# A change to a kernel

A Trainium2 kernel in raw Bass. Each change is traced through the code before it is run; then its result is given, and at the end why.

## The inputs

The reference program's inputs, by name, type and shape:

~~~text
x: float32 [4, 1024, 256]
ctx_1024: float32 [4, 77, 256]
L0_xattn_Wq: float32 [256, 1024]
L0_xattn_bq: float32 [1024]
L0_xattn_Wk: float32 [256, 1024]
L0_xattn_bk: float32 [1024]
L0_xattn_Wv: float32 [256, 1024]
L0_xattn_bv: float32 [1024]
L0_xattn_Wo: float32 [1024, 256]
L0_xattn_bo: float32 [256]
L0_xattn_gamma: float32 [256]
L0_xattn_beta: float32 [256]
L0_ffn_Wg: float32 [256, 32]
L0_ffn_W1: float32 [32, 256, 128]
L0_ffn_W2: float32 [32, 128, 256]
L0_ffn_W3: float32 [32, 256, 128]
L0_ffn_Ws1: float32 [256, 256]
L0_ffn_Ws2: float32 [256, 256]
L0_ffn_Ws3: float32 [256, 256]
~~~

## The kernel

This version passes the check below. Parts that the changes do not touch are left out, as marked.

~~~python
from contextlib import ExitStack
import concourse.bass as bass
from concourse import mybir
F32 = mybir.dt.float32
BF16 = mybir.dt.bfloat16
U8 = mybir.dt.uint8
I32 = mybir.dt.int32
U32 = mybir.dt.uint32
ALU = mybir.AluOpType
ACT = mybir.ActivationFunctionType
AX = mybir.AxisListType.X
P = 128
BANK = 512
# ... lines 14 to 16 left out
def attention_moe_kernel(nc, x, ctx, Wq, bq, Wk, bk, Wv, bv, Wo, bo, gamma, beta,
                         Wg, W1, W2, W3, Ws1, Ws2, Ws3, out):
    B, S, D = x.shape
    SK = ctx.shape[1]
    HD = Wq.shape[1]
    DH = 64
    NH = HD // DH
    E, _, H = W1.shape
    HS = Ws1.shape[1]
    TOPK = 4
    EPS_LN, EPS_ATT = 1e-5, 1e-3
    T = B * S
    KC = D // P
    HP = HD // P
    HK = NH * SK
    CK = (HK + P - 1) // P
    HKP = CK * P
    BK = B * SK
    HB = BANK // SK
    SB = -(-NH // HB)
    TG = 4
    GT = TG * P
    NT = T // P
    NG = NT // TG
    CAP = 4 * T * TOPK // E
# ... lines 42 to 44 left out
    ROW = D + 2 * E
    Y_AT, W_AT = D, D + E
# ... lines 47 to 57 left out
    MID = NG // 2
# ... lines 59 to 64 left out
    xn2T_d = nc.dram_tensor("xn2T_d", [NG, P, KC * GT], F32, kind="Internal").ap()
    x2_d = nc.dram_tensor("x2_d", [T, D], F32, kind="Internal").ap()
    y_d = nc.dram_tensor("y_d", [YROWS, D], F32, kind="Internal").ap()
    with ExitStack() as stack:
        def sb(name, shape, dt=F32, scope=stack):
            return scope.enter_context(nc.sbuf_tensor(name, shape, dt))
# ... lines 71 to 77 left out
        A = avo[:, :, 0:KC * HK].rearrange("p b (k n) -> p k b n", k=KC)
        VO = avo[:, :, KC * HK:AVO].rearrange("p b (c n) -> p b c n", c=CK)
# ... lines 80 to 84 left out
        before = sb("before", [P, P], BF16)
        onesb = sb("onesb", [P, P], BF16)
        iota_e = sb("iota_e", [P, E])
        region = sb("region", [P, E])
        region0 = sb("region0", [P, E])
# ... lines 90 to 93 left out
        ln1 = sb("ln1", [P, NT, 2])
        ln1g = sb("ln1g", [P, 2, TG, 2])
        wg = sb("wg", [P, KC, E])
        ws13 = sb("ws13", [P, KC, 2 * HS])
        ws2 = sb("ws2", [P, KC, D])
        gamma_b = sb("gamma_b", [P, D])
        beta_b = sb("beta_b", [P, D])
        zero = sb("zero", [P, D])
        filler = sb("filler", [P, ROW])
# ... lines 103 to 108 stand in the diff
        wk_sb = sb("wk_sb", [P, KC, HD], scope=p0)
        wv_sb = sb("wv_sb", [P, KC, HD], scope=p0)
        wo_sb = sb("wo_sb", [P, HP, D], scope=p0)
        NB = 3 * HP + KC
        bias_rows = sb("bias_rows", [NB, P], scope=p0)
        biasT = sb("biasT", [P, NB], scope=p0)
# ... lines 115 to 121 left out
        voT = sb("voT", [P, B, HKP], scope=p0)
        st1 = sb("st1", [P, NT, 6], scope=p0)
        mv1 = sb("mv1", [P, NT, 2], scope=p0)
        nw1 = sb("nw1", [P, 4, NT], scope=p0)
        p0.close()
        xin = sb("xin", [P, TG, D])
# ... lines 128 to 134 stand in the diff
        count = sb("count", [P, E])
        fill_at = sb("fill_at", [P, E], I32)
        nblk_i = sb("nblk_i", [P, 2, E], I32)
        nblk = sb("nblk", [P, E])
        upto = sb("upto", [P, E, E])
        blocks_upto = sb("blocks_upto", [P, E])
# ... lines 141 to 148 left out
        nmax = sb("nmax", [P, 2, NH], scope=p1)
        ssum = sb("ssum", [P, 2, NH], scope=p1)
# ... lines 151 to 154 left out
        x2 = sb("x2", [P, 2, TG, D], scope=p1)
        rows = sb("rows", [P, 2, TG, ROW], scope=p1)
# ... lines 157 to 162 left out
        nw3 = sb("nw3", [P, 4, TG], scope=p1)
        nmr3 = sb("nmr3", [P, TG], scope=p1)
        logits = sb("logits", [P, TG, E], scope=p1)
# ... lines 166 to 168 left out
        lexp = sb("lexp", [P, TG, E], scope=p1)
# ... lines 170 to 176 left out
        pos = sb("pos", [P, TG, E], scope=p1)
# ... lines 178 to 183 left out
        slot = sb("slot", [P, 2, TG, TOPK], U32, scope=p1)
# ... lines 185 to 191 left out
        eo = sm[:, :, :].rearrange("p i n -> p (i n)")[:, 0:NX * D].rearrange("p (q d) -> p q d", q=NX)
        yrow = sb("yrow", [P, NX], U32)
        base = sb("base", [P, NT, D])
        final_at = RING * TOPK * TG * D
        gate_at = final_at + RING * TG * D
        assert gate_at + 2 * KC * GT <= E * EW
        ysum = big[:, 0:final_at].rearrange("p (i k t d) -> p i k t d", i=RING, k=TOPK, t=TG)
# ... lines 199 to 204 stand in the diff
        def bank(i, n=1):
            return psum[:, i * BANK:(i + n) * BANK]
        scores_ps, pt_ps, o_ps, m_ps = bank(0, 3), bank(3, 3), bank(6), bank(7)
        def head_scores(h0, h1):
            at = h0 // HB * BANK + h0 % HB * SK
            return scores_ps[:, at:at + (h1 - h0) * SK]
        s = {n: sem(n) for n in """consts_raw consts upto_raw upto_ready
# ... lines 212 to 214 left out
            xn_ready xt_psum xnT_sbuf scores_psum nmax_ready exped inverted probs_ready
            pt_psum pT_sbuf out_psum res_ready res_stats mv2_ready scaled_ready ln2_step xb_ready x2_ready
            x2_stats mv3_ready ln3_step nmr3_ready rows_ready xn2T_psum xn2T_sbuf xn2T_stored
            logits_psum logits_sbuf lmax_ready lshifted lexped lsum_ready linv_ready prob_ready top_ready topi_ready
            topf_ready onehot_ready mask_ready gsum_ready earlier_ready prefix_psum pos_sbuf valid_ready base_ready
# ... lines 220 to 226 left out
        lists_ready = [sem(f"lists_ready{p}") for p in range(2)]
        x2_stored = [sem(f"x2_stored{p}") for p in range(2)]
        ld_xg = [sem(f"ld_xg{p}") for p in range(2)]
        ld_x = [sem(f"ld_xblk{i}") for i in range(NX)]
        scattered = [sem(f"scattered{i}") for i in range(NX)]
        ld_x2g = [sem(f"ld_x2g{p}") for p in range(2)]
        base_stored = [sem(f"base_stored{p}") for p in range(2)]
# ... lines 234 to 236 left out
        def wait(eng, name, n):
            if not isinstance(n, int) or n > 0:
                eng.wait_ge(s[name] if isinstance(name, str) else name, n)
# ... lines 240 to 249 left out
        def ago(j, p, d):
            return j + (p - d) // 2, (p - d) % 2
        def live(j, p):
            return not isinstance(j, int) or 0 <= 2 * j + p < NG
        def tile_ago(j, p, t, d):
            return (*ago(j, p, -((t - d) // TG)), (t - d) % TG)
        def num(j, p, t=None):
            return j * 2 + p if t is None else j * (2 * TG) + (p * TG + t)
        def wrap(n, size):
            return n % size
        def phase1(eng, step, first=1):
# ... lines 261 to 266 stand in the diff
                        step(j, p, t)
        def drain(step, first, last):
            for n in range(first, last + 1):
                step(NG // 2 + n // (2 * TG), n // TG % 2, n % TG)
        def turns(eng, stages, order, n, load_turn=None):
# ... lines 272 to 311 left out
        def p0_moved(eng, *qs):
            for e in ("act", "dve"):
                last = max((moved_by[e].index(q) for q in qs if mover[q] == e), default=None)
                if last is not None:
                    eng.wait_ge(s["p0_" + e], last + 1)
# ... lines 317 to 322 left out
        def phase1_over(eng):
            for p in range(2):
                eng.wait_ge(lists_ready[p], 16 * TG * TOPK * NG // 2)
                eng.wait_ge(x2_stored[p], 16 * NG // 2)
            eng.wait_ge(s["xn2T_stored"], 16 * NG)
            eng.wait_ge(s["weights_ready"], NG)
# ... lines 329 to 331 left out
        def _(sp):
# ... lines 333 to 352 left out
            def load_x(j, p, t):
                sp.dma_start(xin[:, t, :], xt[bass.ds(wrap(num(j, p, t), NT) * P, P), :]).then_inc(ld_xin[t], 16)
# ... lines 355 to 369 left out
            def step(j, p, t):
                jn, pn = ago(j, p, -1)
# ... lines 372 to 377 left out
                if t == 2 and live(j, p):
                    wait(sp, "x2_ready", num(*ago(j, p, 1)) * TG)
                    sp.dma_start(xres[:, p, :, :], xt[bass.ds(num(j, p) * GT, GT), :]
                                 .rearrange("(t p) d -> p t d", p=P)).then_inc(ld_xres[p], 16)
                if t == 3 and live(*ago(j, p, 1)):
                    jh, ph = ago(j, p, 1)
                    wait(sp, "x2_ready", (num(jh, ph) + 1) * TG)
                    sp.dma_start(x2_d[bass.ds(num(jh, ph) * GT, GT), :].rearrange("(t p) d -> p t d", p=P),
                                 x2[:, ph, :, :]).then_inc(x2_stored[ph], 16)
                if t == 1 and live(*ago(j, p, 2)):
                    jh, ph = ago(j, p, 2)
                    wait(sp, "xn2T_sbuf", (num(jh, ph) + 1) * 2)
                    sp.dma_start(xn2T_d[bass.ds(num(jh, ph), 1), :, :].rearrange("o p n -> (o p) n"),
                                 xn2T[:, :, :].rearrange("p k n -> p (k n)")).then_inc(s["xn2T_stored"], 16)
            for p in range(2):
                for t in range(TG):
                    step(0, p, t)
            with sp.Fori(1, NG // 2 - 1) as j:
                for p in range(2):
                    for t in range(TG):
# ... lines 398 to 419 stand in the diff
            for t in range(TG):
                sp.wait_ge(ld_xin[t], 16 * (NG + 1))
# ... lines 422 to 438 stand in the diff
                sp.reg_load(fill_from, fill_at[0:1, e:e + E // 4])
# ... lines 440 to 448 stand in the diff
            first_row = [sp.alloc_register(f"first_row{q}") for q in range(NX)]
            def load_turn(i):
                sp.reg_load(first_row, tab[0:1, bass.ds(i * NX, NX)])
                for q in range(NX):
                    at = sp.snap(first_row[q], min_val=0, max_val=DUMMY)
                    wait(sp, "eo_ready", (i - 1) * NX + (q + 1))
# ... lines 455 to 461 stand in the diff
                sp.wait_ge(base_stored[p], 16 * MID // 2)
            for g in range(MID, NG):
                sp.dma_start(xg_end[g - MID], xn2T_d[g:g + 1, :, :].rearrange("o p (k n) -> (o p) k n", k=KC)
                             ).then_inc(ld_xg_end, 16)
            with sp.Fori(1, NG + 1) as i:
                load_turn(i)
                sp.dma_start(base[:, bass.ds((i - 1) * TG, TG), :], x2_d[bass.ds((i - 1) * GT, GT), :]
                             .rearrange("(t p) d -> p t d", p=P)).then_inc(s["ld_base"], 16)
            with sp.Fori(NG + 1, TURNS) as i:
# ... lines 471 to 474 left out
            def load_y(g):
                wait(sp, "ysum_step", (g - RING + 1) * TOPK)
# ... lines 477 to 479 left out
            def store_final(g):
                wait(sp, "ysum_step", (g + 1) * TOPK)
# ... lines 482 to 489 left out
            for p in range(RING):
                sp.wait_ge(stored[p], 16 * NG // RING)
        @block.gpsimd
        def _(pool):
# ... lines 494 to 510 left out
            for rows_sb, at in ((filler, YPAIRS), (dummy_rows, YPAIRS + E * P)):
                pool.iota(rows_sb[:, Y_AT:W_AT], [[P, E]], base=at, channel_multiplier=1, **kw).then_inc(s["consts_raw"], 1)
# ... lines 513 to 525 left out
            def step(j, p, t):
# ... lines 527 to 537 left out
                if t < 3 and live(*ago(j, p, 3)):
# ... lines 539 to 544 left out
                    for i in range(*((0, 4), (4, 10), (10, 16))[t]):
                        tt, k = i // TOPK, i % TOPK
# ... lines 547 to 564 left out
        def p0_copy(eng, dst, src, bias=None):
# ... lines 566 to 598 left out
        def _(act):
# ... lines 600 to 606 left out
            def norm_x(j, p, t):
                wait(act, "ln1g_ready", num(j, p) + 1)
                wait(act, "res_ready", num(j, p, t) + (1 - TG))
                wait(act, ld_xin[t], (num(j, p) + 1) * 16)
                nc.scalar.activation(xn[:, t, :], xin[:, t, :], ACT.Identity, scale=ln1g[:, p, t, 0:1],
                                     bias=ln1g[:, p, t, 1:2]).then_inc(s["xn_ready"], 1)
            def move_xnT(j, p, t):
                wait(act, "scores_psum", (num(j, p, t) - 1) * SB)
                wait(act, "xt_psum", num(j, p, t) + 1)
                nc.scalar.activation(xnT[:, t % 2, :, :].rearrange("p k n -> p (k n)"), pt_ps[:, HKP:HKP + D], ACT.Copy
                                     ).then_inc(s["xnT_sbuf"], 1)
            def move_xn2T(jh, ph, half):
                g = num(jh, ph)
                wait(act, "xn2T_stored", g * 16)
                wait(act, "xn2T_psum", g * 2 + (half + 1))
                nc.scalar.activation(xn2T[:, :, half * 2 * P:(half + 1) * 2 * P],
                                     m_ps.rearrange("p (k n) -> p k n", k=KC), ACT.Copy).then_inc(s["xn2T_sbuf"], 1)
            act.wait_ge(s["p0_psum"], number[("v", HP - 1)] + 1)
            norm_x(0, 0, 0)
# ... lines 626 to 696 stand in the diff
                    shared_silu(g, c)
            phase1_over(act)
            act.wait_ge(s["tab_ready"], 2)
            def silu(b, q, _):
                wait(act, "eh_ready", b - 1)
                wait(act, "eh_psum", b + 1)
                nc.scalar.activation(eg[:, q % 2, :], bank(2 + q % 2)[:, 0:H], ACT.Silu).then_inc(s["eg_ready"], 1)
            def move_eo(b, q, e):
                x = q % NX
                wait(act, scattered[x], (b - x) * (16 // NX))
                nc.scalar.activation(yrow[:, x:x + 1], xblk[:, x, bass.ds(e + Y_AT, 1)], ACT.Copy
                                     ).then_inc(s["yrow_ready"], 1)
                wait(act, "eo_psum", b + 1)
                nc.scalar.activation(eo[:, x, :], bank(6 + q % 2)[:, 0:D], ACT.Copy,
                                     scale=xblk[:, x, bass.ds(e + W_AT, 1)]).then_inc(s["eo_ready"], 1)
# ... lines 712 to 715 left out
        def rsqrt(dve, name, base, var, eps, w):
            def after(i):
                dve.wait_ge(s[name], base + i)
            nc.vector.tensor_scalar(w[:, 0, :], var, eps, None, ALU.add).then_inc(s[name], 1)
# ... lines 720 to 723 left out
            nc.vector.tensor_scalar(w[:, 2, :].bitcast(I32), w[:, 1, :].bitcast(I32), -1.0, float(RSQRT_SEED),
                                    ALU.mult, ALU.add).then_inc(s[name], 1)
# ... lines 726 to 735 left out
        def _(dve):
# ... lines 737 to 804 left out
            def second_scale(jh, ph):
                g = num(jh, ph)
                wait(dve, "mv2_ready", (g + 1) * TG)
                rsqrt(dve, "ln2_step", g * RSQRT_OPS, mv2[:, :, 1], EPS_ATT, nw2)
            def residual(jh, ph):
                g = num(jh, ph)
                wait(dve, "xb_ready", g + 1)
                wait(dve, "ln2_step", (g + 1) * RSQRT_OPS)
                for t in range(TG):
                    wait(dve, "scaled_ready", g * TG + (t + 1))
                    wait(dve, x2_stored[ph], jh * 16)
                    wait(dve, "rows_ready", (g - 1) * TG)
                    nc.vector.scalar_tensor_tensor(x2[:, ph, t, :], scaled[:, t, :], nw2[:, 2, t:t + 1],
                                                   xres[:, ph, t, :], ALU.mult, ALU.add).then_inc(s["x2_ready"], 1)
            def third_norm(jh, ph):
                g = num(jh, ph)
                for t in range(TG):
                    wait(dve, "x2_ready", g * TG + (t + 1))
                    nc.vector.bn_stats(st3[:, t, :], x2[:, ph, t, :]).then_inc(s["x2_stats"], 1)
                x2_stats_due((g + 1) * TG)
                for t in range(TG):
                    nc.vector.bn_aggr(mv3[:, t, :], st3[:, t, :]).then_inc(s["mv3_ready"], 1)
            def third_scale(jh, ph):
                g = num(jh, ph)
                wait(dve, "rows_ready", g * TG)
                wait(dve, "mv3_ready", (g + 1) * TG)
                rsqrt(dve, "ln3_step", g * RSQRT_OPS, mv3[:, :, 1], EPS_LN, nw3)
                wait(dve, "ln3_step", (g + 1) * RSQRT_OPS)
                nc.vector.scalar_tensor_tensor(nmr3[:, :], mv3[:, :, 0], -1.0, nw3[:, 2, :], ALU.mult, ALU.mult
                                               ).then_inc(s["nmr3_ready"], 1)
            def over_e(a):
                return a.unsqueeze(2).to_broadcast([P, TG, E])
            def shift_logits(jh, ph):
                g = num(jh, ph)
                wait(dve, "logits_sbuf", g + 1)
                nc.vector.tensor_reduce(lmax[:, :], logits[:, :, :], AX, ALU.max).then_inc(s["lmax_ready"], 1)
                wait(dve, "lmax_ready", g + 1)
                nc.vector.tensor_tensor(lexp[:, :, :], logits[:, :, :], over_e(lmax[:, :]), ALU.subtract
                                        ).then_inc(s["lshifted"], 1)
            def choose(jh, ph):
                g = num(jh, ph)
                wait(dve, "lexped", g + 1)
                nc.vector.tensor_reduce(lsum[:, :], lexp[:, :, :], AX, ALU.add).then_inc(s["lsum_ready"], 1)
                wait(dve, "lsum_ready", g + 1)
                nc.vector.reciprocal(linv[:, :], lsum[:, :]).then_inc(s["linv_ready"], 1)
                wait(dve, "linv_ready", g + 1)
                nc.vector.tensor_tensor(prob[:, :, :], lexp[:, :, :], over_e(linv[:, :]), ALU.mult
                                        ).then_inc(s["prob_ready"], 1)
                probs_due(g + 1)
                for t in range(TG):
                    nc.vector.max(top[:, t, :], prob[:, t, :]).then_inc(s["top_ready"], 1)
                tops_due((g + 1) * TG)
                for t in range(TG):
                    nc.vector.max_index(topi[:, t, :], top[:, t, :], prob[:, t, :]).then_inc(s["topi_ready"], 1)
            def mark(jh, ph):
                g = num(jh, ph)
                wait(dve, "topi_ready", (g + 1) * TG)
                nc.vector.tensor_copy(topf[:, :, :], topi[:, :, 0:TOPK]).then_inc(s["topf_ready"], 1)
                wait(dve, "topf_ready", g + 1)
                nc.vector.tensor_tensor(onehot[:, :, :, :].rearrange("p t k e -> p (t k) e"),
                                        iota_e[:, :].unsqueeze(1).to_broadcast([P, TG * TOPK, E]),
                                        topf[:, :, :].rearrange("p t k -> p (t k)").unsqueeze(2)
                                        .to_broadcast([P, TG * TOPK, E]), ALU.is_equal).then_inc(s["onehot_ready"], 1)
                wait(dve, "onehot_ready", g + 1)
                with nc.allow_low_precision(reason="sums of at most one 1"):
                    nc.vector.tensor_reduce(mask[:, :, :], onehot[:, :, :, :].rearrange("p t k e -> p t e k"), AX,
                                            ALU.add).then_inc(s["mask_ready"], 1)
                wait(dve, "mask_ready", g + 1)
                wait(dve, "prefix_psum", g)
                nc.vector.tensor_reduce(gsum[:, :], mask[:, :, :].rearrange("p t e -> p e t"), AX, ALU.add
                                        ).then_inc(s["gsum_ready"], 1)
                wait(dve, "gsum_ready", g + 1)
                nc.vector.tensor_tensor(before_sum[:, 1 - ph, :], before_sum[:, ph, :], gsum[:, :], ALU.add
                                        ).then_inc(s["earlier_ready"], 1)
            def label(jh, ph):
                g = num(jh, ph)
                wait(dve, "pair_ready", g)
                nc.vector.tensor_tensor(pairs_e[:, :, :, :].rearrange("p t k e -> p (t k) e"),
                                        onehot[:, :, :, :].rearrange("p t k e -> p (t k) e"),
                                        pair[:, :, :].rearrange("p t k -> p (t k)").unsqueeze(2)
                                        .to_broadcast([P, TG * TOPK, E]), ALU.mult).then_inc(s["pairs_e_ready"], 1)
                wait(dve, "pairs_e_ready", g + 1)
                nc.vector.tensor_scalar(pair[:, :, :], pair[:, :, :], float(GT), None, ALU.add).then_inc(s["pair_ready"], 1)
                wait(dve, lists_ready[ph], jh * (16 * TG * TOPK))
                with nc.allow_low_precision(reason="whole numbers, sums of one of them and zeros"):
                    nc.vector.tensor_reduce(rows[:, ph, :, Y_AT:W_AT],
                                            pairs_e[:, :, :, :].rearrange("p t k e -> p t e k"), AX, ALU.add
                                            ).then_inc(s["rows_of_y_ready"], 1)
                nc.vector.tensor_tensor(rows[:, ph, :, W_AT:ROW], prob[:, :, :], mask[:, :, :], ALU.mult
                                        ).then_inc(s["weights_ready"], 1)
            def place(jh, ph):
                g = num(jh, ph)
                wait(dve, "pos_sbuf", g + 1)
                nc.vector.tensor_scalar(valid[:, :, :], pos[:, :, :], float(CAP), None, ALU.is_lt
                                        ).then_inc(s["valid_ready"], 1)
                nc.vector.tensor_tensor(base_e[:, :, :], pos[:, :, :],
                                        region[:, :].unsqueeze(1).to_broadcast([P, TG, E]), ALU.add
                                        ).then_inc(s["base_ready"], 1)
                wait(dve, "base_ready", g + 1)
                nc.vector.tensor_tensor(slot_e[:, :, :], base_e[:, :, :], valid[:, :, :], ALU.mult
                                        ).then_inc(s["slot_e_ready"], 1)
                wait(dve, "slot_e_ready", g + 1)
                nc.vector.tensor_tensor(picked[:, :, :, :], onehot[:, :, :, :],
                                        slot_e[:, :, :].unsqueeze(2).to_broadcast([P, TG, TOPK, E]), ALU.mult
                                        ).then_inc(s["picked_ready"], 1)
                wait(dve, "picked_ready", g + 1)
                nc.vector.tensor_reduce(slotf[:, :, :], picked[:, :, :, :], AX, ALU.add).then_inc(s["slotf_ready"], 1)
                wait(dve, "slotf_ready", g + 1)
                nc.vector.tensor_scalar(slot[:, ph, :, :], slotf[:, :, :], trash_p[:, 0:1], None, ALU.add
                                        ).then_inc(s["slot_ready"], 1)
            def step(j, p, t):
                n = num(j, p, t)
                heads = "p (h k) -> p h k"
                g1, g2, g3 = (ago(j, p, d) for d in (1, 2, 3))
                if t == 1 and live(*g2):
                    shift_logits(*g2)
                if live(j, p):
                    wait(dve, "exped", (n - 1) * SB)
                    for i, (h0, h1) in enumerate(((0, 2 * HB), (2 * HB, NH))):
# ... lines 924 to 928 left out
                        nc.vector.tensor_reduce(mx.rearrange("p (b h) -> p b h", b=2) if i == 0 else mx, sc, AX, ALU.max,
                                                negate=True).then_inc(s["nmax_ready"], 1)
# ... lines 931 to 941 left out
                jm, pm, tm = tile_ago(j, p, t, 2)
                if live(jm, pm):
                    m = num(jm, pm, tm)
                    wait(dve, "scaled_ready", m + 1 - TG)
                    wait(dve, "out_psum", m + 1)
                    nc.vector.tensor_tensor(res[:, tm, :], o_ps[:, 0:D], xn[:, tm, :], ALU.add
                                            ).then_inc(s["res_ready"], 1)
                    wait(dve, "res_ready", m + 1)
                    nc.vector.bn_stats(st2[:, tm, :], res[:, tm, :]).then_inc(s["res_stats"], 1)
                if live(j, p):
                    wait(dve, "probs_ready", n - 1)
                    wait(dve, "exped", (n + 1) * SB)
                    nc.vector.reciprocal(sinv[:, t % 2, :], ssum[:, t % 2, :]).then_inc(s["inverted"], 1)
                if t == 1 and live(*g2):
                    mark(*g2)
                if t == 1 and live(*g1):
                    second_norm(*g1)
                if t == 2 and live(*g1):
                    third_norm(*g1)
# ... lines 961 to 967 stand in the diff
                sg_in, sh_out = (sg, sh) if g < MID else (sg_end, sh_end)
# ... lines 969 to 996 stand in the diff
            tab_op(nc.vector.tensor_copy(nblk[:, :], nblk_i[:, 1, :]))
            dve.wait_ge(s["upto_ready"], 1)
            tab_op(nc.vector.tensor_tensor(nupto[:, :, :], upto[:, :, :],
                                           nblk[:, :].unsqueeze(1).to_broadcast([P, E, E]), ALU.mult))
            tab_op(nc.vector.tensor_reduce(blocks_upto[:, :], nupto[:, :, :], AX, ALU.add))
            tab_op(nc.vector.tensor_tensor(past[:, :, :], blocks_upto[:, :].unsqueeze(1).to_broadcast([P, 2, E]),
                                           block_i[:, :].unsqueeze(2).to_broadcast([P, 2, E]), ALU.is_le))
            tab_op(nc.vector.tensor_tensor(pastn[:, :, :], past[:, :, :],
                                           nblk[:, :].unsqueeze(1).to_broadcast([P, 2, E]), ALU.mult))
            expert, first, at, row, row1, past_end, turn_e, turned = (tabw[:, i, :] for i in range(8))
            tab_op(nc.vector.tensor_reduce(expert, past[:, :, :], AX, ALU.add))
            tab_op(nc.vector.tensor_reduce(first, pastn[:, :, :], AX, ALU.add))
            tab_op(nc.vector.tensor_tensor(at, block_i[:, :], first, ALU.subtract))
            tab_op(nc.vector.tensor_scalar(row, expert, float(REG), None, ALU.mult))
# ... lines 1011 to 1023 left out
            nc.vector.tensor_copy(tab[:, :], o_ps[0:3, 0:BLOCKS]).then_inc(s["tab_ready"], 1)
# ... lines 1025 to 1046 left out
            def sum_group(g):
                p = g % RING
                wait(dve, ld_y[p], (g // RING + 1) * 16 * TOPK)
                flat = "p t d -> p (t d)"
                for k in range(TOPK):
                    if k:
                        wait(dve, "ysum_step", g * TOPK + k)
# ... lines 1054 to 1070 left out
        def _(pe):
            mm = nc.tensor.matmul
# ... lines 1073 to 1075 left out
            def product(q):
# ... lines 1077 to 1080 left out
                if kind == "ctx":
                    pe.wait_ge(s["ld_ctx"], 16)
                    for k in range(KC):
                        last = transpose(ps[:, k * SK:(k + 1) * SK], ctx_sb[:, q[1], k * P:(k + 1) * P])
                    return last
                if kind == "wq":
                    pe.wait_ge(s["ld_wq"], 16)
                    for k in range(KC):
                        last = transpose(ps[:, k * P:(k + 1) * P], wq_sb[:, k, q[1] * P:(q[1] + 1) * P])
                    return last
                if kind in "kv":
# ... lines 1092 to 1094 left out
                    for k in range(KC):
                        last = mm(ps[:, 0:BK], w_sb[:, k, q[1] * P:(q[1] + 1) * P], ctxT[:, k, :], start=k == 0,
                                  stop=k == KC - 1)
                    return last
                if kind == "a":
                    _, d, h = q
                    half = slice(h % 2 * DH, (h % 2 + 1) * DH)
# ... lines 1102 to 1105 left out
                if kind == "vo":
                    _, d, h = q
                    half = slice(h % 2 * DH, (h % 2 + 1) * DH)
# ... lines 1109 to 1115 left out
                for i in range(min(4, CK - c)):
                    last = transpose(ps[:, i * P:(i + 1) * P], voT[:, b, (c + i) * P:(c + i + 1) * P])
# ... lines 1118 to 1126 left out
            def transpose_x(j, p, t):
                wait(pe, "xn_ready", num(j, p, t) + 1)
                for k in range(KC):
                    last = transpose(pt_ps[:, HKP + k * P:HKP + (k + 1) * P], xn[:, t, k * P:(k + 1) * P])
# ... lines 1131 to 1134 left out
            def step(j, p, t):
                n = num(j, p, t)
                b = batch(j, p)
                if live(j, p):
                    wait(pe, "xnT_sbuf", n + 1)
                    for c in range(SB):
# ... lines 1141 to 1143 left out
                        for k in range(KC):
                            last = mm(head_scores(h0, h1), xnT[:, t % 2, k, :], A[:, k, bass.ds(b, 1), cols],
# ... lines 1146 to 1148 left out
                j2, p2 = ago(j, p, 2)
                def transpose_rows(jr, pr, half):
                    for tt in range(2):
                        for k in range(KC):
                            last = transpose(m_ps[:, (k * 2 + tt) * P:(k * 2 + tt + 1) * P],
                                             rows[:, pr, half * 2 + tt, k * P:(k + 1) * P])
                    last.then_inc(s["xn2T_psum"], 1)
                if t == 2 and live(j2, p2):
                    wait(pe, "earlier_ready", num(j2, p2))
                    wait(pe, "logits_sbuf", num(j2, p2) + 1)
                    wait(pe, "mask_ready", num(j2, p2) + 1)
                    for tt in range(TG):
# ... lines 1161 to 1164 left out
                        last = mm(counts, onesb[:, :], before_sum[:, p2, :], start=False, stop=True)
                    last.then_inc(s["prefix_psum"], 1)
                if t == 0 and live(j2, p2):
                    wait(pe, "pos_sbuf", num(j2, p2))
                    wait(pe, "rows_ready", num(j2, p2) * TG + 2)
                    transpose_rows(j2, p2, 0)
                jm, pm, tm = tile_ago(j, p, t, 1)
                jn, pn, tn = tile_ago(j, p, t, -1)
                if live(jn, pn) and live(j, p):
                    wait(pe, "pT_sbuf", (n - 1) * 3)
                    transpose_x(jn, pn, tn).then_inc(s["xt_psum"], 1)
                jo, po, to = tile_ago(j, p, t, 2)
                if live(jo, po):
                    m = num(jo, po, to)
                    wait(pe, "res_ready", m)
                    for c in range(CK):
                        if c % 4 == 0:
                            wait(pe, "pT_sbuf", m * 3 + (c // 4 + 1))
                        last = mm(o_ps[:, 0:D], pT[:, to % 2, c, :], VO[:, bass.ds(batch(jo, po), 1), c, :],
                                  start=c == 0, stop=c == CK - 1)
                    last.then_inc(s["out_psum"], 1)
                if t == 0 and live(j2, p2):
                    wait(pe, "xn2T_sbuf", num(j2, p2) * 2 + 1)
                    wait(pe, "rows_ready", num(j2, p2) * TG + 4)
                    transpose_rows(j2, p2, 1)
                if live(jm, pm):
                    m = num(jm, pm, tm)
                    wait(pe, "pT_sbuf", m * 3)
                    wait(pe, "xnT_sbuf", min(m + 3, NT + 1) if isinstance(m, int) else m + 3)
                    wait(pe, "probs_ready", m + 1)
                    for c in range(CK):
                        last = transpose(pt_ps[:, c * P:(c + 1) * P], sm[:, tm % 2, c * P:(c + 1) * P])
                        if c % 4 == 3 or c == CK - 1:
                            last.then_inc(s["pt_psum"], 1)
                if t == 0 and live(j2, p2):
                    wait(pe, "xn2T_sbuf", num(j2, p2) * 2 + 2)
                    for tt in range(TG):
                        for k in range(KC):
                            last = mm(m_ps[:, tt * E:(tt + 1) * E], xn2T[:, k, tt * P:(tt + 1) * P], wg[:, k, :],
                                      start=k == 0, stop=k == KC - 1)
                    last.then_inc(s["logits_psum"], 1)
            phase1(pe, step)
            drain(step, 0, 1)
            pe.wait_ge(s["exped"], NT * SB)
            pe.wait_ge(s["pT_sbuf"], NT * 3)
            pe.wait_ge(s["xnT_sbuf"], NT + 1)
            def s_up(g, c):
                if g < MID:
                    wait(pe, ld_xg[g % 2], g // 2 * 16 + 16)
# ... lines 1214 to 1220 stand in the diff
                                  start=k == 0, stop=k == KC - 1)
                last.then_inc(s["s_psum"], 1)
            def s_down(g):
                wait(pe, "s_gated", g * 2 + 2)
                hT = sh if g < MID else sh_end
                for t in range(TG):
                    if t % 2 == 0:
                        wait(pe, "z_added", (g - 1) * 2 + (t // 2 + 1))
                    for c in range(KC):
                        last = mm(bank(4 + t // 2)[:, t % 2 * D:(t % 2 + 1) * D], hT[:, c, t * P:(t + 1) * P],
# ... lines 1231 to 1250 stand in the diff
                last = transpose(o_ps[0:3, n * P:n * P + size], tabf[0:size, n, :])
            last.then_inc(s["tab_psum"], 1)
            s_up(3, 0)
            s_down(2)
            s_up(3, 1)
# ... lines 1256 to 1258 left out
            pe.wait_ge(s["z_added"], 2 * MID)
            def block_T(b, q, _):
# ... lines 1261 to 1263 left out
                for k in range(KC):
                    last = transpose(bank(q % 2)[:, k * P:(k + 1) * P], xblk[:, x, k * P:(k + 1) * P])
                last.then_inc(s["xbT_psum"], 1)
            def block_up(b, q, e):
                wait(pe, "eh_ready", b - 1)
                wait(pe, "xbT_sbuf", b + 1)
                for k in range(KC):
                    last = mm(bank(2 + q % 2)[:, 0:2 * H], xbT[:, q % 2, k, :],
                              ew[:, bass.ds(e, 1), k * 2 * H:(k + 1) * 2 * H], start=k == 0, stop=k == KC - 1)
                last.then_inc(s["eh_psum"], 1)
# ... lines 1274 to 1311 left out
~~~

## The check

Each version is built for the chip and then run in the instruction-level simulator with its race detector on. The run must end, and the outputs must be finite and agree with the reference within bounds. A version can fail by a data race, a semaphore race, a deadlock, NaN or inf, wrong values, a read of memory that it has not written, or a refusal by the build. The simulator fills memory that was never written with NaN and refuses most reads of bytes that still belong to an earlier tile.

## Change 1, to the kernel above

~~~diff
--- before.py
+++ after.py
@@ -103,6 +103,7 @@
         dummy_rows = sb("dummy_rows", [P, ROW])
         pair = sb("pair", [P, TG, TOPK])
         before_sum = sb("before_sum", [P, 2, E], BF16)
+        early = sb("early", [P, 3, TG, D])
         p0 = ExitStack()
         ctx_sb = sb("ctx_sb", [SK, B, D], scope=p0)
         ctxT = sb("ctxT", [P, KC, BK], scope=p0)
@@ -128,7 +129,9 @@
         xn = sb("xn", [P, TG, D])
         sm = sb("sm", [P, 2, HKP])
         pT = sb("pT", [P, 2, CK, P])
-        x2g = (xin[:, :, :], xn[:, :, :])
+        as_k = "p t d -> p (t d)"
+        xg_mid = [early[:, i, :, :].rearrange(as_k).rearrange("p (k n) -> p k n", k=KC) for i in range(2)]
+        x2g = (xin[:, :, :], xn[:, :, :], early[:, 2, :, :], early[:, 0, :, :])
         xg = pT[:, :, 0:KC * TG, :].rearrange("p i (k c) n -> p i k (c n)", k=KC)
         sg = sm[:, 0, 0:KC * GT].rearrange("p (k n) -> p k n", k=KC)
         sh = sm[:, 1, 0:KC * GT].rearrange("p (k n) -> p k n", k=KC)
@@ -199,6 +202,8 @@
         final = big[:, final_at:gate_at].rearrange("p (i t d) -> p i t d", i=RING, t=TG)
         sg_end = big[:, gate_at:gate_at + KC * GT].rearrange("p (k n) -> p k n", k=KC)
         sh_end = big[:, gate_at + KC * GT:gate_at + 2 * KC * GT].rearrange("p (k n) -> p k n", k=KC)
+        xg_mid += [xg[:, 0, :, :], xg[:, 1, :, :]]
+        assert MID == len(x2g) == len(xg_mid)
         xg_end = [xg[:, 0, :, :], xg[:, 1, :, :]] + [x[:, :, :].rearrange("p t d -> p (t d)").rearrange("p (k n) -> p k n", k=KC)
                                                      for x in (xin, xn)]
         psum = stack.enter_context(nc.psum_tensor("psum", [P, 8 * BANK], F32))
@@ -261,6 +266,8 @@
             for g in range(2 * first):
                 for t in range(TG):
                     step(g // 2, g % 2, t)
+            if first == NG // 2:
+                return
             with eng.Fori(first, NG // 2) as j:
                 for p in range(2):
                     for t in range(TG):
@@ -398,22 +405,26 @@
                         step(j, p, t)
             for t in range(TG):
                 step(NG // 2 - 1, 0, t)
+            def load_xg(g):
+                sp.dma_start(xg_mid[g], xn2T_d[g:g + 1, :, :].rearrange("o p (k n) -> (o p) k n", k=KC)
+                             ).then_inc(ld_xg[g % 2], 16)
+            def load_x2g(g):
+                sp.dma_start(x2g[g], x2_d[g * GT:(g + 1) * GT, :].rearrange("(t p) d -> p t d", p=P)
+                             ).then_inc(ld_x2g[g % 2], 16)
+            sp.wait_ge(s["xn2T_stored"], 16 * MID)
+            for p in range(2):
+                sp.wait_ge(x2_stored[p], 16 * MID // 2)
+            load_xg(0)
+            load_xg(1)
+            load_x2g(2)
             sp.wait_ge(s["scores_psum"], (NT - 2 * TG) * SB)
             sp.wait_ge(s["out_psum"], NT - 2 * TG)
             for t in range(TG):
                 load_experts(EARLY + (MIDDLE - EARLY) * t // TG, EARLY + (MIDDLE - EARLY) * (t + 1) // TG, "weights")
                 step(NG // 2 - 1, 1, t)
-            def load_xg(g):
-                wait(sp, "s_psum", (g - 1) * 2)
-                sp.dma_start(xg[:, g % 2, :, :], xn2T_d[g:g + 1, :, :].rearrange("o p (k n) -> (o p) k n", k=KC)
-                             ).then_inc(ld_xg[g % 2], 16)
-            def load_x2g(g):
-                wait(sp, base_stored[g % 2], g // 2 * 16)
-                sp.dma_start(x2g[g % 2], x2_d[g * GT:(g + 1) * GT, :].rearrange("(t p) d -> p t d", p=P)
-                             ).then_inc(ld_x2g[g % 2], 16)
             def store_base(g):
                 wait(sp, "z_added", (g + 1) * 2)
-                sp.dma_start(x2_d[g * GT:(g + 1) * GT, :].rearrange("(t p) d -> p t d", p=P), x2g[g % 2]
+                sp.dma_start(x2_d[g * GT:(g + 1) * GT, :].rearrange("(t p) d -> p t d", p=P), x2g[g]
                              ).then_inc(base_stored[g % 2], 16)
             drain(step, 0, 1)
             sp.wait_ge(s["out_psum"], NT)
@@ -422,17 +433,17 @@
             sp.wait_ge(s["xn_ready"], NT + 2)
             sp.wait_ge(s["xt_psum"], NT + 1)
             sp.wait_ge(s["res_ready"], NT)
-            for p in range(2):
-                sp.wait_ge(x2_stored[p], 16 * (NG // 2 - p))
-            sp.wait_ge(s["xn2T_stored"], 16 * (NG - 1))
+            for g in range(2, MID):
+                sp.wait_ge(ld_xg[g % 2], 16)
+                load_xg(g)
             for g in range(2):
-                load_xg(g)
                 load_x2g(g)
             sp.wait_ge(s["scores_psum"], NT * SB)
             load_experts(MIDDLE, E, "weights")
+            sp.wait_ge(s["s_psum"], 2)
+            sp.wait_ge(ld_x2g[1], 16)
+            load_x2g(3)
             drain(step, 2, 2 * TG - 1)
-            load_xg(2)
-            load_xg(3)
             sp.wait_ge(s["fill_ready"], 1)
             fill_from = [sp.alloc_register(f"fill{k}") for k in range(E // 4)]
             for e in range(0, E, E // 4):
@@ -440,9 +451,6 @@
                 for r in fill_from:
                     at = sp.snap(r, min_val=0, max_val=DUMMY - P)
                     sp.dma_start(lists[bass.ds(at, P), :], filler[:, :]).then_inc(s["filled"], 16)
-            for g in range(2):
-                store_base(g)
-                load_x2g(g + 2)
             sp.wait_ge(s["filled"], 16 * E)
             sp.wait_ge(s["dummy_filled"], 16)
             sp.wait_ge(s["tab_ready"], 1)
@@ -455,7 +463,7 @@
                     sp.dma_start(xblk[:, q, :], lists[bass.ds(at, P), :]).then_inc(ld_x[q], 16)
             phase1_over(sp)
             load_turn(0)
-            for g in range(2, MID):
+            for g in range(MID):
                 store_base(g)
             sp.wait_ge(s["s_psum"], 2 * MID)
             for p in range(2):
@@ -626,71 +634,90 @@
             norm_x(0, 0, 1)
             phase0_over(act)
             move_xnT(0, 0, 0)
+            def take_pos(jr, pr):
+                g = num(jr, pr)
+                wait(act, "slot_e_ready", g)
+                wait(act, "prefix_psum", g + 1)
+                nc.scalar.activation(pos[:, :, :].rearrange("p t e -> p (t e)"), m_ps[:, 0:TG * E], ACT.Copy
+                                     ).then_inc(s["pos_sbuf"], 1)
+            def take_logits(jr, pr):
+                g = num(jr, pr)
+                wait(act, "lshifted", g)
+                wait(act, "logits_psum", g + 1)
+                nc.scalar.activation(logits[:, :, :].rearrange("p t e -> p (t e)"), m_ps[:, 0:TG * E], ACT.Copy
+                                     ).then_inc(s["logits_sbuf"], 1)
+            def exp_logits(jr, pr):
+                wait(act, "lshifted", num(jr, pr) + 1)
+                nc.scalar.activation(lexp[:, :, :], lexp[:, :, :], ACT.Exp).then_inc(s["lexped"], 1)
+            def make_rows(jr, pr):
+                for tt in range(TG):
+                    wait(act, lists_ready[pr], jr * (16 * TG * TOPK))
+                    wait(act, "nmr3_ready", num(jr, pr) + 1)
+                    nc.scalar.activation(rows[:, pr, tt, 0:D], x2[:, pr, tt, :], ACT.Identity,
+                                         scale=nw3[:, 2, tt:tt + 1], bias=nmr3[:, tt:tt + 1]
+                                         ).then_inc(s["rows_ready"], 1)
+            def exp_scores(j, p, t):
+                n = num(j, p, t)
+                wait(act, "inverted", n - 1)
+                wait(act, "pt_psum", (n - 1) * 3)
+                for h in range(NH):
+                    if h % HB == 0:
+                        wait(act, "nmax_ready", n * 2 + (1 if h < 2 * HB else 2))
+                    last = nc.scalar.activation(sm[:, t % 2, h * SK:(h + 1) * SK], head_scores(h, h + 1), ACT.Exp,
+                                                bias=nmax[:, t % 2, h:h + 1], accum_out=ssum[:, t % 2, h:h + 1])
+                    if h % HB == HB - 1 or h == NH - 1:
+                        last.then_inc(s["exped"], 1)
+            def move_pT(j, p, t):
+                m = num(j, p, t)
+                for c in range(0, CK, 4):
+                    wait(act, "out_psum", m - 1)
+                    wait(act, "pt_psum", m * 3 + (c // 4 + 1))
+                    k = min(4, CK - c)
+                    nc.scalar.activation(pT[:, t % 2, c:c + k, :].rearrange("p c n -> p (c n)"),
+                                         pt_ps[:, c * P:(c + k) * P], ACT.Copy).then_inc(s["pT_sbuf"], 1)
             def step(j, p, t):
-                jh, ph = ago(j, p, 1)
-                j2, p2 = ago(j, p, 2)
-                if t == 3 and live(j2, p2):
-                    wait(act, "slot_e_ready", num(j2, p2))
-                    wait(act, "prefix_psum", num(j2, p2) + 1)
-                    nc.scalar.activation(pos[:, :, :].rearrange("p t e -> p (t e)"), m_ps[:, 0:TG * E], ACT.Copy
-                                         ).then_inc(s["pos_sbuf"], 1)
-                if t == 0 and live(j2, p2):
-                    move_xn2T(j2, p2, 0)
+                g1, g2 = ago(j, p, 1), ago(j, p, 2)
                 jn, pn, tn = tile_ago(j, p, t, -1)
-                if live(j, p) and live(jn, pn):
+                jm, pm, tm = tile_ago(j, p, t, 1)
+                jx, px, tx = tile_ago(j, p, t, -2)
+                if t == 3 and live(*g2):
+                    take_pos(*g2)
+                if t == 0 and live(*g2):
+                    move_xn2T(*g2, 0)
+                if live(j, p):
                     move_xnT(jn, pn, tn)
-                if t == 1 and live(j2, p2):
-                    wait(act, "lshifted", num(j2, p2) + 1)
-                    nc.scalar.activation(lexp[:, :, :], lexp[:, :, :], ACT.Exp).then_inc(s["lexped"], 1)
+                if t == 1 and live(*g2):
+                    exp_logits(*g2)
                 if live(j, p):
-                    n = num(j, p, t)
-                    wait(act, "inverted", n - 1)
-                    wait(act, "pt_psum", (n - 1) * 3)
-                    for h in range(NH):
-                        if h % HB == 0:
-                            wait(act, "nmax_ready", n * 2 + (1 if h < 2 * HB else 2))
-                        last = nc.scalar.activation(sm[:, t % 2, h * SK:(h + 1) * SK], head_scores(h, h + 1), ACT.Exp,
-                                                    bias=nmax[:, t % 2, h:h + 1], accum_out=ssum[:, t % 2, h:h + 1])
-                        if h % HB == HB - 1 or h == NH - 1:
-                            last.then_inc(s["exped"], 1)
-                if t == 0 and live(j2, p2):
-                    move_xn2T(j2, p2, 1)
-                jm, pm, tm = tile_ago(j, p, t, 1)
+                    exp_scores(j, p, t)
+                if t == 0 and live(*g2):
+                    move_xn2T(*g2, 1)
                 if live(jm, pm):
-                    m = num(jm, pm, tm)
-                    for c in range(0, CK, 4):
-                        wait(act, "out_psum", m - 1)
-                        wait(act, "pt_psum", m * 3 + (c // 4 + 1))
-                        k = min(4, CK - c)
-                        nc.scalar.activation(pT[:, tm % 2, c:c + k, :].rearrange("p c n -> p (c n)"),
-                                             pt_ps[:, c * P:(c + k) * P], ACT.Copy).then_inc(s["pT_sbuf"], 1)
-                jx, px, tx = tile_ago(j, p, t, -2)
-                if live(jx, px):
+                    move_pT(jm, pm, tm)
+                if live(j, p):
                     norm_x(jx, px, tx)
-                if t == 0 and live(j2, p2):
-                    wait(act, "lshifted", num(j2, p2))
-                    wait(act, "logits_psum", num(j2, p2) + 1)
-                    nc.scalar.activation(logits[:, :, :].rearrange("p t e -> p (t e)"), m_ps[:, 0:TG * E], ACT.Copy
-                                         ).then_inc(s["logits_sbuf"], 1)
-                if t == 3 and live(jh, ph):
-                    for tt in range(TG):
-                        wait(act, lists_ready[ph], jh * (16 * TG * TOPK))
-                        wait(act, "nmr3_ready", num(jh, ph) + 1)
-                        nc.scalar.activation(rows[:, ph, tt, 0:D], x2[:, ph, tt, :], ACT.Identity,
-                                             scale=nw3[:, 2, tt:tt + 1], bias=nmr3[:, tt:tt + 1]
-                                             ).then_inc(s["rows_ready"], 1)
-            phase1(act, step)
+                if t == 0 and live(*g2):
+                    take_logits(*g2)
+                if t == 3 and live(*g1):
+                    make_rows(*g1)
+            phase1(act, step, NG // 2)
             drain(step, 0, 1)
             def shared_silu(g, c):
                 wait(act, "s_gated", (g - 1) * 2 + (c + 1))
                 wait(act, "s_psum", g * 2 + (c + 1))
                 nc.scalar.activation((sg if g < MID else sg_end)[:, c, :], bank(c), ACT.Silu).then_inc(s["s_silu"], 1)
             act.wait_ge(s["pt_psum"], NT * 3)
+            take_pos(NG // 2 - 1, 0)
             shared_silu(0, 0)
             shared_silu(0, 1)
-            drain(step, 2, TG + 1)
+            last_group = NG // 2 - 1, 1
+            make_rows(*last_group)
+            move_xn2T(*last_group, 0)
+            move_xn2T(*last_group, 1)
+            take_logits(*last_group)
+            exp_logits(*last_group)
             shared_silu(1, 0)
-            drain(step, TG + 2, 2 * TG - 1)
+            take_pos(*last_group)
             shared_silu(1, 1)
             for g in range(2, MID):
                 for c in range(KC):
@@ -961,7 +988,7 @@
                 if t == 3 and live(*g2):
                     label(*g2)
             phase1(dve, step, 2)
-            drain(step, 0, 2)
+            drain(step, 0, 1)
             def shared_gate(g, c):
                 wait(dve, "z_psum", g * 2)
                 wait(dve, "s_silu", g * 2 + (c + 1))
@@ -969,28 +996,38 @@
                 nc.vector.tensor_tensor(sh_out[:, c, :], sg_in[:, c, :], bank(2 + c), ALU.mult).then_inc(s["s_gated"], 1)
             def add_shared(g):
                 if g < MID:
-                    wait(dve, ld_x2g[g % 2], g // 2 * 16 + 16)
+                    wait(dve, ld_x2g[g % 2], 32 if g != 1 else 16)
                 for half in range(2):
                     wait(dve, "z_psum", g * 2 + (half + 1))
-                    to = x2g[g % 2][:, 2 * half:2 * half + 2, :] if g < MID else base[:, g * TG + 2 * half:g * TG + 2 * half + 2, :]
+                    to = x2g[g][:, 2 * half:2 * half + 2, :] if g < MID else base[:, g * TG + 2 * half:g * TG + 2 * half + 2, :]
                     to = to.rearrange("p t d -> p (t d)")
                     nc.vector.tensor_tensor(to, to, bank(4 + half), ALU.add).then_inc(s["z_added"], 1)
+            before_last, last_group = (NG // 2 - 1, 0), (NG // 2 - 1, 1)
+            second_scale(*last_group)
+            residual(*last_group)
+            third_norm(*last_group)
+            third_scale(*last_group)
+            label(*before_last)
+            place(*before_last)
             dve.wait_ge(s["pt_psum"], NT * 3)
             shared_gate(0, 0)
             shared_gate(0, 1)
-            drain(step, 3, TG + 1)
-            shared_gate(1, 0)
-            add_shared(0)
-            drain(step, TG + 2, 2 * TG)
+            shift_logits(*last_group)
+            choose(*last_group)
+            mark(*last_group)
             tab_ops = [0]
             def tab_op(ins):
                 ins.then_inc(s["tab_step"], 1)
                 tab_ops[0] += 1
                 dve.wait_ge(s["tab_step"], tab_ops[0])
+            dve.wait_ge(s["count_psum"], 1)
+            tab_op(nc.vector.tensor_scalar(count[:, :], o_ps[:, 0:E], float(CAP), None, ALU.min))
+            nc.vector.tensor_tensor(fill_at[:, :], count[:, :], region0[:, :], ALU.add).then_inc(s["fill_ready"], 1)
+            label(*last_group)
+            place(*last_group)
+            shared_gate(1, 0)
+            add_shared(0)
             tab_op(nc.vector.memset(tabp[:, :], 0))
-            dve.wait_ge(s["count_psum"], 1)
-            tab_op(nc.vector.tensor_scalar(count[:, :], m_ps[:, 0:E], float(CAP), None, ALU.min))
-            nc.vector.tensor_tensor(fill_at[:, :], count[:, :], region0[:, :], ALU.add).then_inc(s["fill_ready"], 1)
             tab_op(nc.vector.tensor_scalar(nblk_i[:, 0, :], count[:, :], float(P - 1), None, ALU.add))
             tab_op(nc.vector.tensor_scalar(nblk_i[:, 1, :], nblk_i[:, 0, :], P.bit_length() - 1, None,
                                            ALU.logical_shift_right))
@@ -1214,7 +1251,7 @@
                 else:
                     wait(pe, ld_xg_end, 16 * (NG - MID))
                 wait(pe, "s_gated", (g - 1) * 2 + (c + 1))
-                xT = xg[:, g % 2, :, :] if g < MID else xg_end[g - MID]
+                xT = xg_mid[g] if g < MID else xg_end[g - MID]
                 for n in range(2):
                     for k in range(KC):
                         last = mm(bank(2 * n + c), ws13[:, k, n * HS + c * P:n * HS + (c + 1) * P], xT[:, k, :],
@@ -1231,20 +1268,21 @@
                                   ws2[:, c, :], start=c == 0, stop=c == KC - 1)
                     if t % 2:
                         last.then_inc(s["z_psum"], 1)
+            drain(step, 2, 2)
             s_up(0, 0)
             s_up(0, 1)
-            drain(step, 2, TG)
+            drain(step, 3, TG)
             s_up(1, 0)
             s_down(0)
             drain(step, TG + 1, 2 * TG - 1)
             pe.wait_ge(s["earlier_ready"], NG)
-            pe.wait_ge(s["pos_sbuf"], NG)
-            mm(m_ps[:, 0:E], onesb[:, :], before_sum[:, NG % 2, :], start=True, stop=True).then_inc(s["count_psum"], 1)
+            pe.wait_ge(s["res_ready"], NT)
+            mm(o_ps[:, 0:E], onesb[:, :], before_sum[:, NG % 2, :], start=True, stop=True
+               ).then_inc(s["count_psum"], 1)
             s_up(1, 1)
             s_up(2, 0)
             s_down(1)
             s_up(2, 1)
-            pe.wait_ge(s["res_ready"], NT)
             pe.wait_ge(s["tab_step"], TAB_OPS)
             for n in range(2):
                 size = min(P, BLOCKS - n * P)
~~~

### Trace

1. The hunks, in order.
 - `early` [P,3,TG,D] is added.
 - `x2g` becomes four buffers (xin, xn, early 2, early 0). `xg_mid` is early 0, early 1, xg 0, xg 1.
 - `phase1` returns after its unrolled part when `first == NG // 2`.
 - SP: groups 0 and 1 of xn2T_d and group 2 of x2_d load before the last group's steps. The other loads move, `store_base` runs after `load_turn(0)`, and several waits go.
 - ACT: `step` is split into helpers and fully unrolled, and the drain is written by hand.
 - DVE: the drain is by hand, `add_shared` has new thresholds, and the count is read from `o_ps` (bank 6).
 - PE: one drain step precedes `s_up(0, ·)`. The count goes to bank 6, and the `pos_sbuf` wait is replaced by `res_ready`.

2. Sizes. `assert MID == len(x2g)` needs MID = 4, so NG = 8 and NT = 32. The views need KC*GT = TG*D. Two D-wide outputs share a 512-word bank in `s_down`, which fits D = 256, KC = 2, GT = 512. Each early slice is then 4 KiB and `early` 12 KiB per partition. The total cannot be formed because allocations are left out.

3. Do the early loads read DRAM already stored? SP has issued group 6's steps, so xn2T stores 0..4 and x2 stores 0..5 are out. The wait is `xn2T_stored` >= 64. Could store 4's increments fill in for store 3? Store 4 waits `xn2T_sbuf` 10, and `move_xn2T` for group 4 waits `xn2T_stored` 4*16 = 64, so store 4 is issued only once 64 is reached. For x2, `x2_stored[p]` >= 32 covers groups 0, 2 and 1, 3. Stores 4 and 5 follow `residual` with jh = 2, which waits 32. Both thresholds are exact, and they cover all groups 0..3, so the removed waits of 64/48 and 112 are not needed by these loads.

4. Semaphores of the loads. `ld_xg[0]`: load 0, SP waits 16, load 2; PE waits 16 and 32. `ld_xg[1]` is the same with 1 and 3. `ld_x2g[0]`: loads 2 and 0 may be in flight together, and completions are not FIFO, but `add_shared` waits 32 for g = 0 and g = 2, the full sum. `ld_x2g[1]`: load 1, `sp.wait_ge(ld_x2g[1], 16)`, load 3; waits are 16 for g = 1 and 32 for g = 3. No wait can be met by a mixed count.

5. Buffers being overwritten. `load_x2g(3)` writes early 0, which PE reads in `s_up(0,0)` and `s_up(0,1)`; `s_psum` >= 2 closes that. `load_xg(2)` and `(3)` write pT, last read by the matmuls counted in `out_psum` NT, awaited first. xin and xn keep `xn_ready` NT+2, `xt_psum` NT+1 and `res_ready` NT. The later `xg_end` loads into pT, xin and xn follow `s_psum` 8 and `base_stored[p]` 32, and four `store_base` calls give exactly 32 per parity. `store_base(g)` waits `z_added` (g+1)*2, and x2_d's group has been read by then, since DVE awaited the load.

6. ACT unrolled. At (0,0,0) it moves xnT of tile 1 and norms tile 2, after the norms of 0 and 1 and the move of 0. A middle trip, group 4 t = 0: xn2T halves and logits of group 2, as before. At tile 31 the old symbolic `live` was always true, so it moved tile 32 and normed 33. The new guard `if live(j, p)` does likewise, reaching `xnT_sbuf` NT+1 = 33 and `xn_ready` 34. PE's loop stays symbolic and gives `xt_psum` 33. Tiles 32 and 33 wait `ld_xin` 144, the count SP also expects. Nothing is lost here.

7. ACT drain. Old steps 2..7 hold take_pos(6), make_rows(7), both moves and logits of 7, exp(7), take_pos(7). The new text calls each once, in that order.

8. DVE drain. Step 1 still does `mark` of group 6 and `second_norm` of 7. Printed next are second_scale, residual, third_norm, third_scale of 7, label and place of 6, later shift, choose, mark, label, place of 7. The old calls of second_scale, residual, third_scale, choose and place sit in omitted lines, so their old positions cannot be compared. Within the printed order, could `mark(7)` overwrite `mask` while PE's prefix of 6 reads it? `place(6)` waits `pos_sbuf` 7, which follows `prefix_psum` 7. `label(6)` reads prob and mask before `choose(7)` and `mark(7)`. The slot buffers follow each label's `lists_ready` wait.

9. Can the new orders cycle?
 - PE prefix(6) needs mask 7 and logits_sbuf 7, both from drain 0..1; then ACT take_pos(6), then DVE place(6).
 - SP issued the loads of groups 0 and 1 without needing later work. PE does s_up(0,0) and (0,1), ACT silu(0,·), DVE gates 1 and 2.
 - ACT make_rows(7) needs `nmr3_ready` 8, given before the gates. The xn2T move of 7 needs store 6, from SP's drain step 1, ahead of SP's `s_psum` 2 wait.
 - PE's logits of 7 feed DVE shift and choose. ACT exp(7) precedes silu(1,0), which needs only s_psum 3 and s_gated 1.
 - PE s_up(1,0) and s_down(0) need s_gated 1 and 2, then prefix(7) and the count. DVE waits `count_psum` after mark(7), having given all of those.
 - ACT take_pos(7) needs slot_e_ready 7 and prefix_psum 8, so place(7), gate(1,0) and add_shared(0) run. PE's s_up(2,0) needs s_gated 3 and ld_xg[0] 32, both given.
 - Does delaying `store_base` starve `tab_ready`? DVE adds in place and no printed consumer before it waits for `base_stored`.

10. The count in bank 6. `before_sum[:, 0]` is what mark(7) writes through `1 - ph`, with `earlier_ready` 8 awaited. `res_ready` 32 puts DVE's last read of `o_ps` before the write. The table transposes into `o_ps` wait `TAB_OPS`; the memset only moved, so the number of tab ops is unchanged and the count read is among them.

11. The removed `pos_sbuf` NG wait protected bank 7. Is a later PE write there unordered? The later block work follows `tab_step` TAB_OPS, and every tab op after the count comes behind place(7), which waits `pos_sbuf` 8. The order is kept transitively.

12. The fill now starts before place(7). It writes from `region0 + count`, while scatters of kept rows lie below the count. The old fill also waited for no printed scatter completion, only `fill_ready`. The count is final because `earlier_ready` 8 is final. Region constants are left out, but the addresses themselves are the same as before.

13. Weighing. No fault follows from the printed lines. Left open are the 12 KiB of space and the omitted DVE calls. The riskiest new access is `load_x2g(3)` into early 0, closed by `sp.wait_ge(s["s_psum"], 2)`. The forecast is that the version passes.

Verdict before the run: it passes the check (chance of passing: 82 in 100).

### Result

The version passed the check. It also gave the right result on a Trainium2 chip.

## Why change 1 passed

A near version deadlocked:

~~~text
DeadlockException: Deadlock detected!
simulate(): machine quiescent with 13 timeline(s) still parked — deadlock:
  The program has branches, so an instruction said to be still to come may never run.
  Core 0: PE is stuck at I-7628 (Matmult, kernel.py:1112): xn_ready (Sem132) is 32 and must be >= 33. Everything found on this core that adds to it has run; ACT I-2992 (Activation, kernel.py:619) is the last in program order.
  Core 0: DVE is stuck at I-5452 (TensorTensor, kernel.py:974): out_psum (Sem142) is 29 and must be >= 30. PE I-7114 (Matmult, kernel.py:1220) adds 1 on each pass of its loop, and PE is stuck in that loop at I-7628; 9 more instructions would add to it.
[cut]
~~~

From that version to this one:

~~~diff
--- before.py
+++ after.py
@@ -685,5 +685,5 @@
                 if t == 0 and live(*g2):
                     move_xn2T(*g2, 0)
-                if live(j, p) and live(jn, pn):
+                if live(j, p):
                     move_xnT(jn, pn, tn)
                 if t == 1 and live(*g2):
@@ -695,5 +695,5 @@
                 if live(jm, pm):
                     move_pT(jm, pm, tm)
-                if live(jx, px):
+                if live(j, p):
                     norm_x(jx, px, tx)
                 if t == 0 and live(*g2):
~~~

ACT's steps are now unrolled, so `live` sees ints: `0 <= 2 * j + p < NG` is false for tiles 32 and 33. PE's loop stays symbolic, so its `live(jn, pn)` is true at tile 31 and it runs `transpose_x` for tile 32, waiting `xn_ready` 33. ACT keeps pace through `if live(j, p):` before `norm_x(jx, px, tx)` and `move_xnT(jn, pn, tn)`: step 30 norms tile 32, step 31 norms 33 and moves 32, giving `xn_ready` 34 and `xnT_sbuf` 33.

The near version asked `live(jx, px)` and `live(jn, pn)`. Its norms ended at tile 31, so the message reads `xn_ready` 32, must be >= 33, with every increment run. PE stood before the output matmuls of tile 29, hence DVE's `out_psum` 29 of 30. The missing move would likely have stopped PE next, later in the same step: with `m` symbolic and equal to 30, the `xnT_sbuf` wait asks for `m + 3` = 33, and the near version's moves end at 32; not run separately. The rule, that the producer must reach the count its waiter asks for, comes from the code and the message. The early loads are ordered after their stores by `sp.wait_ge(s["xn2T_stored"], 16 * MID)` and `sp.wait_ge(x2_stored[p], 16 * MID // 2)`, and the reuse of early 0 is ordered by `sp.wait_ge(s["s_psum"], 2)`.

The trace in hindsight. The forecast was right. Step 6 decided it: it saw that the old symbolic `live` was always true, that PE's loop stays symbolic, and that `if live(j, p)` still gives `xnT_sbuf` 33 and `xn_ready` 34. Recounted, both hold. Step 13 named the load into early 0 as the riskiest access; the near run shows that the guard of step 6 was at least as easy to break. The result settles the open space total of step 2 and the order of the omitted DVE calls in step 8. Step 12 rested partly on region constants that are left out.

To carry over. When one engine's loop with symbolic indices is unrolled into Python ints, evaluate each guard such as `live` at the last trips and recount the increments that engines still looping symbolically wait for.
